# A change to a kernel

A Trainium2 kernel in raw Bass. Each change is traced through the code before it is run; then its result is given, and at the end why.

## The inputs

From the reference program:

~~~python
kernel_name = 'mk_recurrent_d2_jaxref_r8_ce2b8d'
~~~

The reference program's inputs, by name, type and shape:

~~~text
L0_attn_x: float32 [4, 1024, 256]
L0_attn_Wq: float32 [256, 256]
L0_attn_bq: float32 [256]
L0_attn_Bq: float32 [16, 256]
L0_attn_Aq: float32 [256, 16]
L0_attn_Wk: float32 [256, 256]
L0_attn_bk: float32 [256]
L0_attn_Bk: float32 [16, 256]
L0_attn_Ak: float32 [256, 16]
L0_attn_Wv: float32 [256, 256]
L0_attn_bv: float32 [256]
L0_attn_Bv: float32 [16, 256]
L0_attn_Av: float32 [256, 16]
L0_attn_Wo: float32 [256, 256]
L0_attn_bo: float32 [256]
L0_attn_Bo: float32 [16, 256]
L0_attn_Ao: float32 [256, 16]
L0_ffn_gate_w: float32 [32, 256]
L0_ffn_gate_bias: float32 [32]
L0_ffn_fc1_w: float32 [128, 256]
L0_ffn_fc2_w: float32 [256, 128]
L0_ffn_w1: float32 [32, 128, 128]
L0_ffn_w2: float32 [32, 128, 128]
L0_ffn_shared_up_w: float32 [512, 256]
L0_ffn_shared_down_w: float32 [256, 512]
L1_attn_Wq: float32 [2048, 256]
L1_attn_Wk: float32 [2048, 256]
L1_attn_Wv: float32 [2048, 256]
L1_attn_Wo: float32 [256, 2048]
L1_attn_bo: float32 [256]
L1_ffn_w1: float32 [704, 256]
L1_ffn_w2: float32 [704, 256]
L1_ffn_w3: float32 [256, 704]
~~~

## The kernel

This version passes the check below. Parts that the changes do not touch are left out, as marked.

~~~python
from contextlib import ExitStack
import numpy as np
import concourse.bass as bass
from concourse import mybir
F32 = mybir.dt.float32
FR = mybir.dt.float32r
BF16 = mybir.dt.bfloat16
ALU = mybir.AluOpType
ACT = mybir.ActivationFunctionType
AX = mybir.AxisListType
B, L, D = 4, 1024, 256
NTOK = B * L
CH = 512
NCH = NTOK // CH
E = 32
H0, D0 = 16, 16
H1, D1 = 32, 64
FF = 704
EPS = 1e-5
class Chain:
    def __init__(self, sem):
        self.sem, self.n, self.ops = sem, 0, []
    def __call__(self, fn, *waits, inc=True):
        self.ops.append((fn, waits, self.sem if inc else None, 1))
        self.n += inc
        return (self.sem, self.n)
    def dma(self, slot, out, in_, *waits):
        slot.n += 16
        self.ops.append((lambda e: e.dma_start(out, in_), waits, slot.sem, 16))
        return (slot.sem, slot.n)
    def wait(self, *waits):
        self.ops.append((None, waits, None, 0))
    def play(self, eng):
        met = {}
        def need(w):
            if w is None:
                return
            if isinstance(w, list):
                for x in w:
                    need(x)
                return
            sem, value = w
            if met.get(id(sem), 0) < value:
                eng.wait_ge(sem, value)
                met[id(sem)] = value
# ... lines 46 to 53 left out
    def __init__(self, sem):
        self.sem, self.n = sem, 0
class Buf:
    def __init__(self, ap, slot=None):
        self.ap, self.slot, self.free, self.ready = ap, slot, [], []
class Ring:
    def __init__(self, bufs):
        self.bufs, self.at = bufs, 0
    def take(self):
        b = self.bufs[self.at % len(self.bufs)]
        self.at += 1
        return b
class Phase:
    def __init__(self, nc, name):
        self.nc, self.name, self.ctx = nc, name, ExitStack()
        self.count = 0
    def __enter__(self):
        self.ctx.__enter__()
        self.T, self.V, self.S, self.G, self.Q = (
            Chain(self.sem(f"q{x}")) for x in ("pe", "ve", "ac", "po", "sp"))
        return self
    def sem(self, name):
        return self.ctx.enter_context(self.nc.semaphore(f"{self.name}_{name}"))
    def slot(self):
        self.count += 1
        return Slot(self.sem(f"d{self.count}"))
    def sb(self, name, shape, dt=F32):
        return self.ctx.enter_context(self.nc.sbuf_tensor(f"{self.name}_{name}", shape, dt))
    def ring(self, name, n, shape, dt=F32, dma=False):
        return Ring([Buf(self.sb(f"{name}{i}", shape, dt), self.slot() if dma else None) for i in range(n)])
    def play(self):
        with self.nc.Block() as block:
            for on, chain in ((block.sync, self.Q), (block.gpsimd, self.G), (block.scalar, self.S),
                              (block.tensor, self.T), (block.vector, self.V)):
                on(chain.play)
    def __exit__(self, *a):
        return self.ctx.__exit__(*a)
def mm(out, lhsT, rhs, start, stop):
    return lambda e: e.matmul(out, lhsT, rhs, start=start, stop=stop)
def act(out, in_, func, **kw):
    return lambda e: e.activation(out, in_, func, **kw)
def tt(out, a, b, op):
    return lambda e: e.tensor_tensor(out, a, b, op)
def ts(out, a, s1, s2, op0, op1=None):
    if op1 is None:
        return lambda e: e.tensor_scalar(out, a, s1, s2, op0)
    return lambda e: e.tensor_scalar(out, a, s1, s2, op0, op1)
def stt(out, a, s, b, op0, op1):
    return lambda e: e.scalar_tensor_tensor(out=out, in0=a, scalar=s, in1=b, op0=op0, op1=op1)
def copy(out, in_):
    return lambda e: e.tensor_copy(out, in_)
def spread(ap, axis, n):
    x = ap.unsqueeze(axis)
    shape = list(x.shape)
    shape[axis] = n
    return x.broadcast_to(shape)
def tr(out, in_, ident):
    return lambda e: e.transpose(out, in_, ident)
def mm3(T, out, lh, ll, rh, rl, first, last, *waits):
    T(mm(out, lh, rh, first, False), *waits, inc=False)
    T(mm(out, lh, rl, False, False), inc=False)
    return T(mm(out, ll, rh, False, last), inc=last)
def norm(P, M, xt, n, out, st, *waits):
    V, G = P.V, P.G
    stats, mv, var, rstd = st.ap
    now, half_ready = {}, M["half_ready"]
    def sums():
        ms = [V(lambda e, i=i: e.bn_stats(stats[:, i, :], xt[:, i, :]), *waits, st.free) for i in range(n)]
        ms = [V(lambda e, i=i: e.bn_aggr(mv[:, i, :], stats[:, i, :]), ms[i]) for i in range(n)]
        a = V(ts(var[:, 0:n], mv[:, 0:n, 1], EPS, None, ALU.add), ms)
        now["a"] = G(tt(rstd[:, 0:n], var[:, 0:n], M["half"][:, 0:n], ALU.pow), a, half_ready)
    def scale():
        st.free = [V(ts(out[:, i, :], xt[:, i, :], mv[:, i, 0:1], rstd[:, i:i + 1], ALU.subtract, ALU.mult),
                     now["a"]) for i in range(n)]
        return st.free
    return sums, scale
def first_half(nc, A, M, X):
    with Phase(nc, "f") as P:
        T, V, S, G, Q = P.T, P.V, P.S, P.G, P.Q
# ... lines 133 to 142 left out
        qfs = P.ring("qf", 2, [128, CH])
# ... lines 144 to 167 left out
        def load(c):
            b = xts.take()
            b.ready = [Q.dma(b.slot, b.ap[:, :, :], x_t[c], b.free)]
            return b
        def weights():
            def halves(n, part, src, *waits):
                h, l = M[f"{n}_h"][part], M[f"{n}_l"][part]
                a = S(act(h, src, ACT.Copy), *waits)
                return [a, V(tt(l, src, h.bitcast(F32), ALU.subtract), a)]
            al = slice(None)
# ... lines 178 to 199 left out
            def load_experts(k, *waits):
                m_1[k] = Q.dma(sl[k], r_1[k], A["w1T"][:, 8 * k:8 * k + 8, :], *waits)
# ... lines 202 to 207 left out
            def first():
                z = slice(E, 128)
                zs = [V(lambda e, n=n: e.memset(M[n][:, :, z].bitcast(F32), 0.0)) for n in ("wg_h", "wg_l")]
                got["wg"] = [zs, halves("wg", (al, al, slice(0, E)), r_f[:, :, 128:160], m_b)]
                got["wf"] = halves("wf", (al, al, al), r_f[:, :, 0:128], m_b)
                yTs.bufs[0].free = got["wg"][1] + got["wf"]
                got["bqk"] = [V(ts(M["bqk"][:, 0, :], bk[:, 0, :], 0.25, None, ALU.mult), m_b),
                              V(copy(M["bqk"][:, 1, :], bk[:, 1, :]), m_b)]
# ... lines 216 to 238 left out
            def shared_w():
                got["ws"] = halves("ws", (al, al, al), r_s, m_s)
                hss.bufs[0].free = got["ws"] + hss.bufs[0].free
            def experts(k):
                got[k] = halves("w1", (al, slice(8 * k, 8 * k + 8), al), r_1[k], m_1[k])
                b = hss.bufs[place[k][0]]
                b.free = b.free + got[k]
                if k == 1:
                    load_experts(3, got[1])
# ... lines 248 to 250 left out
        got = {}
# ... lines 252 to 254 left out
        def do_front(c):
# ... lines 256 to 268 left out
            xr = []
            def begin():
                f["ms"] = scale()
            def turn(k):
                pb = misc.take()
                for i in range(4):
                    m = T(tr(pb.ap[:, i * 128:(i + 1) * 128], xt.ap[:, i, k * 128:(k + 1) * 128], ident[:, :]),
                          f["ms"], got["w"], pb.free)
                xt.free = [m]
                a = S(act(xh.ap[:, k, :], pb.ap, ACT.Copy), m, xh.free)
                v = V(tt(xl.ap[:, k, :], pb.ap, xh.ap[:, k, :].bitcast(F32), ALU.subtract), a, xl.free)
                pb.free = [v]
                xr.extend([a, v])
            def gate():
                pb = misc.take()
                for k in range(2):
                    m = mm3(T, pb.ap, M["wg_h"][:, k, :], M["wg_l"][:, k, :], xh.ap[:, k, :], xl.ap[:, k, :],
                            k == 0, k == 1, list(xr), pb.free, got["wg"])
                sT = scT.take()
                a = S(act(sT.ap[:, :], pb.ap[0:E, :], ACT.Sigmoid), m, sT.free)
                pb.free = [a]
                f["sT"] = (sT, a)
            def gate_turn():
                sT, a = f["sT"]
                pb = misc.take()
                for i in range(4):
                    m = T(tr(pb.ap[:, i * E:(i + 1) * E], sT.ap[:, i * 128:(i + 1) * 128], ident[0:E, 0:E]),
                          a, pb.free)
                sT.free = [m]
                f["v"] = V(copy(sc.ap[:, :, :], pb.ap[:, 0:4 * E].rearrange("p (i e) -> p i e", e=E)), m, sc.free)
                pb.free = [f["v"]]
            def latent():
                pb = misc.take()
                for k in range(2):
                    m = mm3(T, pb.ap, M["wf_h"][:, k, :], M["wf_l"][:, k, :], xh.ap[:, k, :], xl.ap[:, k, :],
                            k == 0, k == 1, pb.free, got["wf"])
                a = S(act(lh.ap[:, :], pb.ap, ACT.Copy), m, lh.free)
                v2 = V(tt(ll.ap[:, :], pb.ap, lh.ap[:, :].bitcast(F32), ALU.subtract), a, ll.free)
                pb.free = [v2]
                f["lat"] = [a, v2]
            def qk(n, h):
                pb = misc.take()
                o = slice(n * 256 + h * 128, n * 256 + (h + 1) * 128)
                for k in range(2):
                    m = mm3(T, pb.ap, M["wqkv_h"][:, k, o], M["wqkv_l"][:, k, o], xh.ap[:, k, :],
                            xl.ap[:, k, :], k == 0, k == 1, pb.free, got["qk"[n]])
                qf, r1, aa = qfs.take(), r1s.take(), aas.take()
                a = S(act(qf.ap[:, :], pb.ap, ACT.Identity, bias=M["bqk"][:, n, h:h + 1]), m, qf.free, got["bqk"])
                pb.free = [a]
                v1 = V(copy(aa.ap[:, 0, :], qf.ap[:, :]), a, aa.free)
                g1 = G(tt(r1.ap[:, :], qf.ap[:, :], aa.ap[:, 0, :], ALU.subtract), v1, r1.free)
                qf.free = [g1]
                f["qk", n, h] = (r1, aa, v1, g1)
            def qk_rest(n, h):
                r1, aa, v1, g1 = f["qk", n, h]
                v3 = V(copy(aa.ap[:, 1, :], r1.ap[:, :]), g1)
                g2 = G(tt(aa.ap[:, 2, :], r1.ap[:, :], aa.ap[:, 1, :], ALU.subtract), v3)
                r1.free = [g2]
                dst = X["qk"][n, :, h * 128:(h + 1) * 128, c * CH:(c + 1) * CH].rearrange("s p t -> p s t")
                q = Q.dma(aa.slot, dst, aa.ap[:, :, :], v1, v3, g2)
                aa.free = [q]
                stores.append(q)
            def values(j):
                pb = misc.take()
                va = vas.take()
                vm = []
                for i in range(2):
                    t = slice((2 * j + i) * 128, (2 * j + i + 1) * 128)
                    for k in range(2):
                        m = mm3(T, pb.ap[:, i * 256:(i + 1) * 256], xh.ap[:, k, t], xl.ap[:, k, t],
                                M["wqkv_h"][:, k, 512:768], M["wqkv_l"][:, k, 512:768], k == 0, k == 1, pb.free,
                                got["v"])
                for i in range(2):
                    vm.append(V(tt(va.ap[:, i, :, 0:16],
                                   pb.ap[:, i * 256:(i + 1) * 256].rearrange("p (h d) -> p h d", d=16),
                                   M["bvb"][:, :].rearrange("p (h d) -> p h d", d=16), ALU.add),
                                m, va.free, va.ready, got["b"]))
                pb.free = vm
                dst = X["v"][c * CH + j * 256:c * CH + (j + 1) * 256, :].rearrange("(i p) f -> p i f", p=128)
                q = Q.dma(va.slot, dst, va.ap[:, :, :, :].rearrange("p i h d -> p i (h d)"), vm, va.ready)
                va.free = [q]
                stores.append(q)
# ... lines 351 to 363 left out
            def groups():
                v = f["v"]
                m = V(tt(g["sb_"][:, :, :], sc.ap[:, :, :], spread(M["gbb"][:, :], 1, 4), ALU.add),
                      v, gate_free[0])
                tops = [V(lambda e, i=i, j=j: e.max(g["m8"][:, 4 * i + j, :], g["sb_"][:, i, 8 * j:8 * j + 8]),
                          m, gate_free[0]) for i in range(4) for j in range(4)]
                f["tops"] = tops
            def chosen():
# ... lines 372 to 377 left out
                C = lambda n: g["cc"][:, :, n]
                W = lambda n: g["wn"][:, :, n]
# ... lines 380 to 392 left out
            def eight():
                a = f["a"]
                b_ = V(ts(g["nb"][:, :, :], g["sel"][:, :, :], -1.0, 1e30, ALU.add, ALU.mult), a)
                gr = lambda k: g[k][:, :, :].rearrange("p i (j s) -> p i j s", s=8)
                a = V(tt(gr("mk"), gr("sb_"), spread(g["sel"][:, :, :], 3, 8), ALU.mult), a)
                a = V(tt(gr("mk2"), gr("mk"), spread(g["nb"][:, :, :], 3, 8), ALU.add), a, b_)
                ts8 = [V(lambda e, i=i: e.max(g["t8"][:, i, :], g["mk2"][:, i, :]), a) for i in range(4)]
                rps = [V(lambda e, i=i: e.match_replace(out=g["rp"][:, i, :], in_to_replace=g["t8"][:, i, :],
                                                        in_values=g["mk2"][:, i, :], imm_value=-3e38), ts8[i])
                       for i in range(4)]
                f["rps"] = rps
            def weigh():
                rps = f["rps"]
                a = V(ts(g["tk"][:, :, :], g["rp"][:, :, :], -2e38, None, ALU.is_le), rps)
                a = V(tt(g["ww"][:, :, :], sc.ap[:, :, :], g["tk"][:, :, :], ALU.mult), a)
                sc.free = [a]
                b_ = V(lambda e: e.tensor_reduce(g["sm"][:, :], g["ww"][:, :, :], AX.X, ALU.add), a)
                b_ = V(lambda e: e.reciprocal(g["rc"][:, :], g["sm"][:, :]), b_)
                a = V(stt(cw.ap[:, :, :], g["ww"][:, :, :], 2.5, spread(g["rc"][:, :], 2, E),
                          ALU.mult, ALU.mult), b_, cw.free)
                gate_free[0] = [a]
                f["cw"] = a
# ... lines 415 to 425 left out
            def up(e):
                pb = hb.take()
                m = mm3(T, pb.ap, M["w1_h"][:, e, :], M["w1_l"][:, e, :], lh.ap[:, :], ll.ap[:, :], True, True,
                        pb.free, f["lat"], got[e // 8])
                rl, sq = rls.take(), sqs.take()
                a = S(act(rl.ap[:, :], pb.ap, ACT.Relu), m, rl.free)
                pb.free = [a]
                a = S(act(sq.ap[:, :], rl.ap[:, :], ACT.Square), a, sq.free)
                rl.free = [a]
                sq.ready = [a]
                return sq, m
# ... lines 437 to 463 left out
            def turn():
                y = f["y"]
                pb = misc.take()
                for i in range(4):
                    m = T(tr(pb.ap[:, i * 128:(i + 1) * 128], y.ap[:, i, :], ident[:, :]), f["ym"], pb.free)
                y.free = [m]
                yT = yTs.take()
                a = S(act(yT.ap[:, :], pb.ap, ACT.Copy), m, yT.free)
                pb.free = [a]
                f["yT"] = (yT, a)
# ... lines 474 to 526 left out
def first_attention(nc, A, M, X):
    QP = (0, 0, 1, 1, 0, 2)
    KP = (0, 1, 0, 1, 2, 0)
    KS, KX = 96, 99
    with Phase(nc, "a") as P:
        T, V, S, G, Q = P.T, P.V, P.S, P.G, P.Q
# ... lines 533 to 537 left out
        def spare():
            return pv_[1 - turn[0]]
# ... lines 540 to 581 left out
            def piece(j, t, h):
                pb = sb_.take()
                m = T(mm(pb.ap, q6.ap[0:KS, half, j, t * 128:(t + 1) * 128], k6.ap[0:KS, j, h * CH:(h + 1) * CH],
                         True, True), q6.ready, k6.ready, pb.free)
                v = V(lambda e: e.tensor_reduce(mx.ap[:, j * 4 + t, h:h + 1], pb.ap, AX.X, ALU.max, negate=True),
                      m, mx.free)
                pb.free = [v]
                got.append(v)
            def both():
                v = V(tt(nm.ap[:, :], mx.ap[:, :, 0], mx.ap[:, :, 1], ALU.min), got, nm.free)
                mx.free = nm.ready = [v]
# ... lines 593 to 611 left out
        def finish(b, half, oT, ready, place):
            out = []
            def load_x(t):
                xb = xbs.take()
                xb.ready = [Q.dma(xb.slot, xb.ap[:, :], A["x"][b * L + t * 128:b * L + (t + 1) * 128, :], xb.free)]
                return xb
# ... lines 618 to 632 left out
            def two(t):
                xb, av, v = hold[t]
                pb = place()
                for k in range(2):
                    m = T(tr(pb.ap[:, k * 128:(k + 1) * 128], av.ap[:, k * 128:(k + 1) * 128], ident[:, :]),
                          v, pb.free)
                av.free = [m]
                aT = aTs.take()
                a = S(act(aT.ap[:, :, :], pb.ap[:, 0:256].rearrange("p (k t) -> p k t", k=2), ACT.Copy), m, aT.free)
                pb.free = [a]
                hold[t] = [xb, aT, a]
# ... lines 644 to 699 left out
        oT, done = oTs.take(), [[], []]
# ... lines 701 to 737 left out
def gate_network(nc, A, M, X):
    with Phase(nc, "n") as P:
        T, V, S, G, Q = P.T, P.V, P.S, P.G, P.Q
        ps, ident = M["ps"], M["ident"]
        fq = [P.sb(f"fq{i}", [128, 2, 768], FR) for i in range(2)]
        f3 = P.sb("f3", [128, 6, 256], FR)
        raw = [P.sb(f"raw{i}", [128, 2, 768]) for i in range(2)] + [P.sb("raw3", [128, 6, 256])]
# ... lines 745 to 786 left out
        def do_front(c):
# ... lines 788 to 792 left out
            front[c] = (xh, xl, xr)
            def begin():
                f["ms"] = scale()
            def turn(k):
# ... lines 797 to 813 left out
        def do_body(c, side):
# ... lines 815 to 817 left out
            for n in range(6):
# ... lines 819 to 822 left out
                for f in range(2):
                    pb = ab.take()
                    for k in range(2):
                        T(mm(pb.ap, fq[f][:, k, o], xh.ap[:, k, :], k == 0, False), xr, wq, pb.free, inc=False)
                        m = T(mm(pb.ap, fq[f][:, k, o], xl.ap[:, k, :], False, k == 1), inc=k == 1)
                    pa.append((pb, m))
                sg, hf = sgs.take(), hfs.take()
                a = S(act(sg.ap[:, :], pa[0][0].ap, ACT.Sigmoid), pa[0][1], sg.free)
                pa[0][0].free = [a]
                v = V(tt(hf.ap[:, :], pa[1][0].ap, sg.ap[:, :], ALU.mult), a, pa[1][1], hf.free)
                pa[1][0].free = sg.free = [v]
                a = S(act(h_.ap[:, n, :], hf.ap[:, :], ACT.Copy), v, h_.free)
                v = V(tt(l_.ap[:, n, :], hf.ap[:, :], h_.ap[:, n, :].bitcast(F32), ALU.subtract), a, l_.free)
                hf.free = [v]
                hm += [a, v]
            xh.free, xl.free = [m, xh.store], [m, xl.store]
            return h_, l_, hm
        def do_tail(c, h_, l_, hm):
            for j in range(2):
# ... lines 842 to 848 left out
                sg, gq = sgs.take(), gqs.take()
                a = S(act(sg.ap[:, :], pb.ap, ACT.Sigmoid), m, sg.free)
                v = V(tt(gq.ap[:, :, :].rearrange("p i d -> p (i d)"), pb.ap, sg.ap[:, :], ALU.mult), a, gq.free)
                pb.free = sg.free = [v]
                r = c * CH + j * 256
# ... lines 854 to 856 left out
            h_.free = l_.free = [m]
        order = list(range(2, NCH)) + [0, 1]
        for n, ps_ in do_front(order[0]).items():
            for p in ps_:
                p()
        prev = None
        for i, c in enumerate(order):
            side = do_front(order[i + 1]) if i + 1 < NCH else {}
            now = (c, *do_body(c, side))
            if prev:
# ... lines 867 to 871 left out
def second_attention(nc, A, M, X, out):
    NP = H1 // 2
    NQ = L // 128
    with Phase(nc, "b") as P:
        T, V, S, G, Q = P.T, P.V, P.S, P.G, P.Q
        ps, ident = M["ps"], M["ident"]
        bank = [Buf(ps[:, i, :]) for i in range(8)]
        s_ = Ring(bank[0:3])
        pj = Ring(bank[3:5])
        t_ = Ring(bank[5:7])
        o_ = Ring(bank[7:8])
        cos, sin = P.sb("cos", [128, L]), P.sb("sin", [128, L])
        bob = P.sb("bob", [128, 256])
        maskf = P.sb("maskf", [128, 128])
        mask = P.sb("mask", [128, 128], BF16)
        identb = P.sb("identb", [128, 128], BF16)
        x = Buf((M["xh"], M["xl"]), P.slot())
        raws = P.ring("raw", 2, [128, 2, 256], dma=True)
        whs = P.ring("wh", 2, [128, 2, 256], FR)
        wls = P.ring("wl", 2, [128, 2, 256], FR)
        vraws = P.ring("vraw", 1, [128, 2, 256], dma=True)
        vhs = P.ring("vh", 1, [128, 2, 256], FR)
        vls = P.ring("vl", 1, [128, 2, 256], FR)
        qfs = P.ring("qf", 2, [128, L])
        rts = P.ring("rt", 2, [128, L])
        for r in rts.bufs:
            r.slots = [P.slot(), P.slot()]
        qps = Ring([Buf([P.sb(f"qp{n}{i}", [128, L], FR) for n in "hl"]) for i in range(2)])
        kds = Ring([Buf([P.sb(f"kd{n}{i}", [128, 2, L], FR) for n in "hl"]) for i in range(2)])
        vvs = P.ring("vv", 2, [128, NQ, 256])
        pps = P.ring("pp", 5, [128, 2, 256])
        pts = P.ring("pt", 4, [128, 4, 128])
        gps = P.ring("gp", 4, [128, L])
        oT = P.sb("oT", [128, NP // 2, L])
        oT_free = [[[], []] for _ in range(NP // 2)]
        wos = P.ring("wo", 1, [128, NP // 2, 256], dma=True)
        nms = P.ring("nm", 8, [128, 2])
        sms = P.ring("sm", 8, [128, 2])
        rcs = P.ring("rc", 8, [128, 2])
        gxs = P.ring("gx", 1, [128, 3, 256], dma=True)
        s1s = P.ring("s1", 1, [128, 256])
        s2s = P.ring("s2", 1, [128, 256])
        fos = P.ring("fo", 2, [128, 256], dma=True)
        c0 = P.slot()
        Q.dma(c0, cos[:, :], A["cos"])
        Q.dma(c0, sin[:, :], A["sin"])
        Q.dma(c0, maskf[:, :], A["mask"])
        mc = Q.dma(c0, bob[:, :], A["bo1"].partition_broadcast(128))
        mk = [V(copy(mask[:, :], maskf[:, :]), mc), V(copy(identb[:, :], ident[:, :]))]
        kz = []
        for b in kds.bufs:
            for k in b.ap:
                kz += [V(lambda e, k=k: e.memset(k[0:64, 1, :].bitcast(F32), 0.0)),
                       V(lambda e, k=k: e.memset(k[64:128, 0, :].bitcast(F32), 0.0))]
        for b in pps.bufs:
            b.ready = [G(lambda e, b=b: e.memset(b.ap[:, :, 0:64], 0.0))]
        stores = []
        w_qk = {n: A[f"W1{n}T"].rearrange("(c p) o -> p c o", p=128) for n in "qkv"}
        wo_t = A["W1oT"].rearrange("(n p) o -> p n o", p=128)
        def load_x(b):
            for s in range(2):
                m = Q.dma(x.slot, x.ap[s][:, :, :].bitcast(F32),
                          X["xT"][s, :, :, b * L:(b + 1) * L].rearrange("k p t -> p k t"), x.used)
            x.ready = [m]
        def load_w(p):
            r = raws.take()
            Q.dma(r.slot, r.ap[:, :, 0:128], w_qk["q"][:, :, p * 128:(p + 1) * 128], r.free)
            m = Q.dma(r.slot, r.ap[:, :, 128:256], w_qk["k"][:, :, p * 128:(p + 1) * 128], r.free)
            return split_w(r, whs.take(), wls.take(), m)
        def load_v(p):
            r = vraws.take()
            m = Q.dma(r.slot, r.ap[:, :, :], w_qk["v"][:, :, p * 128:(p + 2) * 128], r.free)
            return split_w(r, vhs.take(), vls.take(), m)
        def split_w(r, h, l, m):
            h.ready = []
            r.free = []
            def high():
                h.ready.append(S(act(h.ap[:, :, :], r.ap[:, :, :], ACT.Copy), m, h.free))
            def low(k):
                a = G(tt(l.ap[:, k, :], r.ap[:, k, :], h.ap[:, k, :].bitcast(F32), ALU.subtract), h.ready[0], l.free)
                r.free.append(a)
                h.ready.append(a)
            return h, l, [high, lambda: low(0), lambda: low(1)]
        def values(x, vw, vv, j):
            vh, vl = vw
            xh, xl = x.ap
            pb = pj.take()
            t = slice(j * 128, (j + 1) * 128)
            for k in range(2):
                m = mm3(T, pb.ap[:, 0:256], xh[:, k, t], xl[:, k, t], vh.ap[:, k, :], vl.ap[:, k, :],
                        k == 0, k == 1, x.ready, vh.ready, pb.free)
            a = S(act(vv.ap[:, j, :], pb.ap[:, 0:256], ACT.Copy), m, vv.free)
            pb.free = [a]
            vv.ready.append(a)
            vh.free = vl.free = x.used = [m]
        def project(x, w, res):
            h, l = w
            xh, xl = x.ap
            def qk(n, f, half):
                pb = pj.take()
                o = slice(n * 128, (n + 1) * 128)
                t = slice(half * CH, (half + 1) * CH)
                for k in range(2):
                    m = mm3(T, pb.ap, h.ap[:, k, o], l.ap[:, k, o], xh[:, k, t], xl[:, k, t], k == 0, k == 1,
                            x.ready, h.ready, pb.free)
                a = S(act(f.ap[:, t], pb.ap, ACT.Copy, scale=1.0 if n else 0.125), m, f.free)
                pb.free = [a]
                h.free = l.free = x.used = [m]
                rt = f.rt
                for i in range(4):
                    j = i ^ 1
                    rt.got[half] = Q.dma(rt.slots[half], rt.ap[32 * i:32 * i + 32, t], f.ap[32 * j:32 * j + 32, t],
                                         a, rt.free)
            def rope(n, f, half):
                rt = f.rt
                t = slice(half * CH, (half + 1) * CH)
                g = G(tt(rt.ap[:, t], rt.ap[:, t], sin[:, t], ALU.mult), rt.got[half], mc)
                v = V(tt(f.ap[:, t], f.ap[:, t], cos[:, t], ALU.mult), rt.got[half], mc)
                f.add[half] = [g, v]
            def add(n, f, half):
                rt = f.rt
                t = slice(half * CH, (half + 1) * CH)
                if half == 0:
                    f.to = (kds if n else qps).take()
                    f.to.ready = [[], []]
                    res["qk"[n]] = f.to
                a = V(tt(f.ap[:, t], f.ap[:, t], rt.ap[:, t], ALU.add), f.add[half])
                h = f.to.ap[0]
                if n == 0:
                    f.high[half] = [S(act(h[:, t], f.ap[:, t], ACT.Copy), a, f.to.free)]
                else:
                    f.high[half] = [S(act(h[64 * i:64 * i + 64, i, t], f.ap[64 * i:64 * i + 64, t], ACT.Copy), a,
                                      f.to.free) for i in range(2)]
                if half:
                    rt.free = [a]
            def low(n, f, half):
                t = slice(half * CH, (half + 1) * CH)
                h, l = f.to.ap
                if n == 0:
                    m = [G(tt(l[:, t], f.ap[:, t], h[:, t].bitcast(F32), ALU.subtract), f.high[half], f.to.free)]
                else:
                    m = [V(tt(l[64 * i:64 * i + 64, i, t], f.ap[64 * i:64 * i + 64, t],
                              h[64 * i:64 * i + 64, i, t].bitcast(F32), ALU.subtract), f.high[half], f.to.free)
                         for i in range(2)]
                f.to.ready[half] = f.high[half] + m
                f.done += f.to.ready[half]
                if half:
                    f.free = f.done
            fq, fk = qfs.take(), qfs.take()
            for f in (fq, fk):
                f.rt, f.add, f.high, f.done = rts.take(), [None, None], [None, None], []
                f.rt.got = [None, None]
            return [[lambda: qk(0, fq, 0)],
                    [lambda: qk(0, fq, 1)],
                    [lambda: rope(0, fq, 0), lambda: qk(1, fk, 0)],
                    [lambda: add(0, fq, 0), lambda: rope(0, fq, 1), lambda: qk(1, fk, 1)],
                    [lambda: low(0, fq, 0), lambda: add(0, fq, 1), lambda: rope(1, fk, 0)],
                    [lambda: low(0, fq, 1), lambda: add(1, fk, 0), lambda: rope(1, fk, 1)],
                    [lambda: low(1, fk, 0), lambda: add(1, fk, 1)],
                    [lambda: low(1, fk, 1)]]
        class Unit:
            pass
        def local_unit(b, p, i, res):
            u = Unit()
            q, kd, vv = res["q"], res["k"], res["vv"]
            v_in = list(vv.ready)
            qk_in = [r for z in (q, kd) for half in z.ready[:i // 4 + 1] for r in half]
            lo = max(0, 128 * i - 64)
            n = 128 * (i + 1) - lo
            half = p % 2
            chunks = [c for c in (0, 1) if i + c > 0]
            def first():
                pb = s_.take()
                sc = pb.ap[:, 0:2 * n].rearrange("p (h k) -> p h k", h=2)
                mm3(T, sc, *(z[:, i * 128:(i + 1) * 128] for z in q.ap), *(z[:, :, lo:lo + n] for z in kd.ap),
                    True, False, qk_in, kz, pb.free)
                m = T(mm(sc[:, :, n - 128:n], identb[:, :], spread(mask[:, :], 1, 2), False, True), mk)
                q.free = kd.free = [m]
                nm, sm = nms.take(), sms.take()
                v = V(lambda e: e.tensor_reduce(nm.ap[:, :], sc, AX.X, ALU.max, negate=True), m, nm.free)
                u.pp = pp = pps.take()
                es = [S(act(pp.ap[:, h, 256 - n:256], sc[:, h, :], ACT.Exp, bias=nm.ap[:, h:h + 1],
                            accum_out=sm.ap[:, h:h + 1]), v, pp.free, sm.free, pp.ready) for h in range(2)]
                pb.free = nm.free = es
                u.es, u.sm = es, sm
            def second():
                rc, sm, pp = rcs.take(), u.sm, u.pp
                v = V(lambda e: e.reciprocal(rc.ap[:, :], sm.ap[:, :]), u.es, rc.free)
                sm.free = [v]
                u.norm = [G(ts(pp.ap[:, h, 256 - n:256], pp.ap[:, h, 256 - n:256], rc.ap[:, h:h + 1], 1.0,
                               ALU.mult, ALU.mult), v) for h in range(2)]
                rc.free = u.norm
            def third():
                pp = u.pp
                pb = t_.take()
                for h in range(2):
                    for c in chunks:
                        at = (2 * c + h) * 128
                        m = T(tr(pb.ap[:, at:at + 128], pp.ap[:, h, c * 128:(c + 1) * 128], ident[:, :]),
                              u.norm, pp.ready, pb.free)
                pp.free = [m]
                u.pt = pt = pts.take()
                at = 256 * chunks[0]
                v = V(copy(pt.ap[:, :, :].rearrange("p a b -> p (a b)")[:, at:512], pb.ap[:, at:512]), m, pt.free)
                pb.free = [v]
                pt.ready = [v]
            def fourth():
# ... lines 1079 to 1081 left out
                for c in chunks:
                    for h in range(2):
                        m = T(mm(po.ap[64 * h:64 * h + 64, (i % 4) * 128:(i % 4 + 1) * 128],
                                 vv.ap[:, i - 1 + c, half * 128 + 64 * h:half * 128 + 64 * h + 64],
                                 u.pt.ap[:, 2 * c + h, :], c == chunks[0], c == 1),
                              u.pt.ready, v_in, po.free)
                u.pt.free = [m]
                if i == NQ - 1:
                    vv.free = [m]
                if i % 4 == 3:
                    evac(p, i // 4, po, m)
            u.stages = (first, second, third, fourth)
            return u
        def evac(p, half, po, m):
            sl = p % (NP // 2)
            a = S(act(oT[:, sl, half * CH:(half + 1) * CH], po.ap, ACT.Copy), m, oT_free[sl][half])
            po.free = [a]
            oT_ready[half].append(a)
        def global_unit(b, p, i, h, res):
            u = Unit()
            q, kd, vv = res["q"], res["k"], res["vv"]
# ... lines 1103 to 1127 left out
            def second():
                rc, sm, pp = rcs.take(), u.sm, u.pp
                v = V(lambda e: e.reciprocal(rc.ap[:, 0:1], sm.ap[:, 0:1]), u.es, rc.free)
                sm.free = [v]
                u.norm = [G(ts(pp.ap[:, 0:n], pp.ap[:, 0:n], rc.ap[:, 0:1], 1.0, ALU.mult, ALU.mult), v)]
                rc.free = u.norm
            def third():
                pp = u.pp
                u.pt = []
                for w in range(0, i + 1, 4):
                    pb = t_.take()
                    e = min(i + 1, w + 4)
                    for c in range(w, e):
                        m = T(tr(pb.ap[:, (c - w) * 128:(c - w + 1) * 128], pp.ap[:, c * 128:(c + 1) * 128],
                                 ident[:, :]), u.norm, pb.free)
                    pt = pts.take()
# ... lines 1144 to 1147 left out
                    pt.ready = [v]
                pp.free = [m]
            def fourth():
                if i % 4 == 0 and h == 0:
                    local_unit.o = o_.take()
                po = local_unit.o
                for c in range(i + 1):
                    at = (p % 2) * 128 + 64 * h
                    m = T(mm(po.ap[64 * h:64 * h + 64, (i % 4) * 128:(i % 4 + 1) * 128],
                             vv.ap[:, c, at:at + 64], u.pt[c // 4].ap[:, c % 4, :], c == 0, c == i),
                          u.pt[c // 4].ready, v_in, po.free)
                    u.pt[c // 4].free = [m]
                if i == NQ - 1 and h == 1:
                    vv.free = [m]
                if i % 4 == 3 and h == 1:
                    evac(p, i // 4, po, m)
            u.stages = (first, second, third, fourth)
# ... lines 1165 to 1167 left out
        def outputs(b, half):
            wo = wos.take()
            wo.ready = [Q.dma(wo.slot, wo.ap[:, :, :], wo_t[:, half * 8:half * 8 + 8, :], wo.free)]
            def piece(t):
# ... lines 1172 to 1178 left out
                pb = pj.take()
                ready = oT_ready[t // 4][-NP // 2:]
                for n in range(8):
                    m = T(mm(pb.ap[:, 0:256], oT[:, n, t * 128:(t + 1) * 128], wo.ap[:, n, :], n == 0, n == 7),
# ... lines 1183 to 1187 left out
                if not half:
                    v = V(tt(fo.ap[:, :], pb.ap[:, 0:256], bob[:, :], ALU.add), m, mc, fo.free)
                    pb.free = [v]
                    fo.free = [Q.dma(fo.slot, part, fo.ap[:, :], v, gxs.bufs[0].free)]
# ... lines 1192 to 1194 left out
                v = V(tt(s1.ap[:, :], pb.ap[:, 0:256], gx.ap[:, 2, :], ALU.add), m, gm, s1.free)
                pb.free = [v]
                v = V(tt(s2.ap[:, :], s1.ap[:, :], gx.ap[:, 0, :], ALU.mult), v, s2.free)
                s1.free = [v]
                v = V(tt(fo.ap[:, :], s2.ap[:, :], gx.ap[:, 1, :], ALU.add), v, fo.free)
                s2.free = gx.free = [v]
                fo.free = [Q.dma(fo.slot, out_d[r, :], fo.ap[:, :], v)]
                stores.append(fo.free[0])
            return [[lambda t=t: piece(t)] for t in range(8)]
        out_d = out
        parts = []
        turns = [(b, p) for b in range(B) for p in range(NP)]
        vw = load_v(0)
        w = load_w(0)
        for f in vw[2] + w[2]:
            f()
        res = {"vv": vvs.take()}
        res["vv"].ready = []
        work = project(x, w[:2], res)
        for i in range(8):
            for f in work[i]:
                f()
            values(x, vw[:2], res["vv"], i)
        w = load_w(1)
        for f in w[2]:
            f()
        vw = load_v(2)
        pipe = []
        side = []
        def step(unit, more):
            if unit is not None:
                unit.stages[0]()
            pipe.insert(0, unit)
            for f in more:
                f()
            for at, stage in ((1, 1), (3, 2), (4, 3)):
                if len(pipe) > at and pipe[at] is not None:
                    pipe[at].stages[stage]()
            del pipe[5:]
        for n, (b, p) in enumerate(turns):
            if p < NP - 1:
                units = [local_unit(b, p, i, res) for i in range(NQ)]
            else:
                units = [global_unit(b, p, i, h, res) for i in range(NQ) for h in range(2)]
            nxt = None
            work = [[] for _ in range(8)]
            if n + 1 < len(turns):
                nxt = dict(res)
                work = project(x, w[:2], nxt)
                if n + 2 < len(turns):
                    w = load_w(turns[n + 2][1])
                    work[6] += w[2][0:2]
                    work[7] += w[2][2:3]
                if p % 2 == 0 and n + 2 < len(turns):
                    vn = vvs.take()
                    vn.ready = []
                    work[0] += vw[2][0:2]
                    work[1] += vw[2][2:3]
                if p < NP - 2:
                    for i in range(4):
                        work[4 + i].append(lambda i=i, vn=vn, vw=vw: values(x, vw[:2], vn, p % 2 * 4 + i))
                elif p == NP - 2 and b + 1 < B:
                    work[4].append(lambda: load_x(b + 1))
                if p % 2:
                    nxt["vv"] = vn
            if len(units) > 8:
                later = [[lambda i=i, vn=vn, vw=vw: values(x, vw[:2], vn, i)] if nxt else [] for i in range(8)]
                work = [z for i in range(8) for z in (work[i], later[i])]
            for i, unit in enumerate(units):
                more = list(work[i])
                if side:
                    more += side.pop(0)
                step(unit, more)
            if p in (NP // 2 - 1, NP - 1):
                side = outputs(b, p // (NP // 2))
                if n + 1 == len(turns):
                    for z in side:
                        step(None, z)
            if nxt is not None:
                res = nxt
                if p % 2 and n + 3 < len(turns):
                    vw = load_v(turns[n + 3][1])
        Q.wait(*stores)
        P.play()
def build(nc, A, out):
    X = {
        "qk": nc.dram_tensor("qk_parts", [2, 3, 256, NTOK], BF16).ap(),
        "v": nc.dram_tensor("v_rows", [NTOK, H0 * 32], F32).ap(),
        "xT": nc.dram_tensor("xT_parts", [2, 2, 128, NTOK], F32).ap(),
        "x1": nc.dram_tensor("x1_rows", [NTOK, D], F32).ap(),
        "g2": nc.dram_tensor("g2_rows", [NTOK, D], F32).ap(),
        "part": nc.dram_tensor("part_rows", [L, D], F32).ap(),
    }
    with ExitStack() as ctx:
        def sb(name, shape, dt=F32):
            return ctx.enter_context(nc.sbuf_tensor(name, shape, dt))
        M = {
            "ps": ctx.enter_context(nc.psum_tensor("ps", [128, 8, 512], F32)),
            "ident": sb("ident", [128, 128]),
            "half": sb("half", [128, 8]),
# ... lines 1295 to 1297 left out
        with ExitStack() as c0:
            M["g"] = c0.enter_context(nc.sbuf_tensor("g", [128, 32, 256], F32))
            M["wo"] = c0.enter_context(nc.sbuf_tensor("wo", [128, 2, 256], F32))
            M["bob"] = c0.enter_context(nc.sbuf_tensor("bob", [128, 256], F32))
            with ExitStack() as c1:
                def sb1(name, shape, dt=F32):
                    return c1.enter_context(nc.sbuf_tensor(name, shape, dt))
# ... lines 1305 to 1324 left out
def tail_only(nc, A, out):
    X = {
        "xT": nc.dram_tensor("xT_parts", [2, 2, 128, NTOK], F32).ap(),
        "x1": nc.dram_tensor("x1_rows", [NTOK, D], F32).ap(),
        "part": nc.dram_tensor("part_rows", [L, D], F32).ap(),
        "g2": nc.dram_tensor("g2_rows", [NTOK, D], F32).ap(),
    }
    with ExitStack() as ctx:
        M = {
            "ps": ctx.enter_context(nc.psum_tensor("ps", [128, 8, 512], F32)),
            "ident": ctx.enter_context(nc.sbuf_tensor("ident", [128, 128], F32)),
            "xh": ctx.enter_context(nc.sbuf_tensor("xh", [128, 2, L], FR)),
            "xl": ctx.enter_context(nc.sbuf_tensor("xl", [128, 2, L], FR)),
            "half": ctx.enter_context(nc.sbuf_tensor("half", [128, 8], F32)),
        }
        with ExitStack() as c0:
            M["g"] = c0.enter_context(nc.sbuf_tensor("g", [128, 32, 256], F32))
# ... lines 1342 to 1350 left out
def dump(nc, M, out):
    with Phase(nc, "z") as P:
        sl = P.slot()
        P.Q.wait(P.Q.dma(sl, out.rearrange("(n p) d -> p n d", p=128), M["g"][:, :, :]))
        P.play()
STOP = 0
def layout(inputs):
    def t(a):
        return np.ascontiguousarray(np.asarray(a).T)
# ... lines 1360 to 1385 left out
    cos, sin = np.cos(ang), np.sin(ang)
# ... lines 1387 to 1391 left out
def kernel(**inputs):
    from concourse import bacc
    from concourse.bass_utils import run_bass_kernel_spmd
    nc = bacc.Bacc("TRN2", target_bir_lowering=False, num_devices=1)
    arrays, A = {}, {}
    for name, a in layout(inputs).items():
        arrays[f"in_{name}"] = a
        A[name] = nc.dram_tensor(f"in_{name}", a.shape, mybir.dt.from_np(a.dtype), kind="ExternalInput").ap()
    out = nc.dram_tensor("out_0", (NTOK, D), F32, kind="ExternalOutput").ap()
    build(nc, A, out)
    r = run_bass_kernel_spmd(nc, [arrays], core_ids=[0])
    return r.results[0]["out_0"].reshape(B, L, D)
~~~

## The check

Each version is built for the chip and then run in the instruction-level simulator with its race detector on. The run must end, and the outputs must be finite and agree with the reference within bounds. A version can fail by a data race, a semaphore race, a deadlock, NaN or inf, wrong values, a read of memory that it has not written, or a refusal by the build. The simulator fills memory that was never written with NaN and refuses most reads of bytes that still belong to an earlier tile. The race detector takes semaphore waits and drains, with what follows from them, as order. Queue order serves between TensorE's matmuls and transposes, except in the row-tile case below; on another engine it does not order a compute instruction's write after an earlier compute instruction's read, whatever the distance. It also counts as data races, when nothing orders them, two engines on one PSUM bank and 32-partition quadrant, reads included; two matmuls from different row tiles of one tiling mode into one bank and quadrant; and two Pool instructions in which different Q7 cores both read or both write the same 16 partitions, the cores being counted from each operand's start partition. A wait on an engine's compute instruction covers its earlier compute instructions. Most reads of SBUF or PSUM bytes last written under another tensor's name are refused, padding included.

## Change 1, to the kernel above

~~~diff
--- before.py
+++ after.py
@@ -886,20 +886,20 @@
         mask = P.sb("mask", [128, 128], BF16)
         identb = P.sb("identb", [128, 128], BF16)
         x = Buf((M["xh"], M["xl"]), P.slot())
-        raws = P.ring("raw", 2, [128, 2, 256], dma=True)
+        raws = P.ring("raw", 1, [128, 2, 256], dma=True)
         whs = P.ring("wh", 2, [128, 2, 256], FR)
         wls = P.ring("wl", 2, [128, 2, 256], FR)
         vraws = P.ring("vraw", 1, [128, 2, 256], dma=True)
         vhs = P.ring("vh", 1, [128, 2, 256], FR)
         vls = P.ring("vl", 1, [128, 2, 256], FR)
-        qfs = P.ring("qf", 2, [128, L])
+        qfs = P.ring("qf", 3, [128, L])
         rts = P.ring("rt", 2, [128, L])
         for r in rts.bufs:
             r.slots = [P.slot(), P.slot()]
         qps = Ring([Buf([P.sb(f"qp{n}{i}", [128, L], FR) for n in "hl"]) for i in range(2)])
         kds = Ring([Buf([P.sb(f"kd{n}{i}", [128, 2, L], FR) for n in "hl"]) for i in range(2)])
         vvs = P.ring("vv", 2, [128, NQ, 256])
-        pps = P.ring("pp", 5, [128, 2, 256])
+        pps = P.ring("pp", 4, [128, 2, 256])
         pts = P.ring("pt", 4, [128, 4, 128])
         gps = P.ring("gp", 4, [128, L])
         oT = P.sb("oT", [128, NP // 2, L])
@@ -964,71 +964,74 @@
             pb.free = [a]
             vv.ready.append(a)
             vh.free = vl.free = x.used = [m]
+        class Part:
+            pass
         def project(x, w, res):
             h, l = w
             xh, xl = x.ap
             def qk(n, f, half):
+                if half == 0:
+                    f.raw, f.rt = qfs.take(), rts.take()
+                    f.got, f.add, f.high, f.done = [None, None], [None, None], [None, None], []
                 pb = pj.take()
                 o = slice(n * 128, (n + 1) * 128)
                 t = slice(half * CH, (half + 1) * CH)
                 for k in range(2):
                     m = mm3(T, pb.ap, h.ap[:, k, o], l.ap[:, k, o], xh[:, k, t], xl[:, k, t], k == 0, k == 1,
                             x.ready, h.ready, pb.free)
-                a = S(act(f.ap[:, t], pb.ap, ACT.Copy, scale=1.0 if n else 0.125), m, f.free)
+                src, rt = f.raw.ap, f.rt
+                a = S(act(src[:, t], pb.ap, ACT.Copy, scale=1.0 if n else 0.125), m, f.raw.free)
                 pb.free = [a]
                 h.free = l.free = x.used = [m]
-                rt = f.rt
                 for i in range(4):
                     j = i ^ 1
-                    rt.got[half] = Q.dma(rt.slots[half], rt.ap[32 * i:32 * i + 32, t], f.ap[32 * j:32 * j + 32, t],
-                                         a, rt.free)
+                    f.got[half] = Q.dma(rt.slots[half], rt.ap[32 * i:32 * i + 32, t], src[32 * j:32 * j + 32, t],
+                                        a, rt.free)
             def rope(n, f, half):
-                rt = f.rt
                 t = slice(half * CH, (half + 1) * CH)
-                g = G(tt(rt.ap[:, t], rt.ap[:, t], sin[:, t], ALU.mult), rt.got[half], mc)
-                v = V(tt(f.ap[:, t], f.ap[:, t], cos[:, t], ALU.mult), rt.got[half], mc)
+                g = G(tt(f.rt.ap[:, t], f.rt.ap[:, t], sin[:, t], ALU.mult), f.got[half], mc)
+                v = V(tt(f.raw.ap[:, t], f.raw.ap[:, t], cos[:, t], ALU.mult), f.got[half], mc)
                 f.add[half] = [g, v]
             def add(n, f, half):
-                rt = f.rt
+                src, rt = f.raw.ap, f.rt
                 t = slice(half * CH, (half + 1) * CH)
                 if half == 0:
                     f.to = (kds if n else qps).take()
                     f.to.ready = [[], []]
                     res["qk"[n]] = f.to
-                a = V(tt(f.ap[:, t], f.ap[:, t], rt.ap[:, t], ALU.add), f.add[half])
+                a = V(tt(src[:, t], src[:, t], rt.ap[:, t], ALU.add), f.add[half])
                 h = f.to.ap[0]
                 if n == 0:
-                    f.high[half] = [S(act(h[:, t], f.ap[:, t], ACT.Copy), a, f.to.free)]
+                    f.high[half] = [S(act(h[:, t], src[:, t], ACT.Copy), a, f.to.free)]
                 else:
-                    f.high[half] = [S(act(h[64 * i:64 * i + 64, i, t], f.ap[64 * i:64 * i + 64, t], ACT.Copy), a,
+                    f.high[half] = [S(act(h[64 * i:64 * i + 64, i, t], src[64 * i:64 * i + 64, t], ACT.Copy), a,
                                       f.to.free) for i in range(2)]
+                f.to.ready[half] = list(f.high[half])
                 if half:
                     rt.free = [a]
-            def low(n, f, half):
+            def low(n, f, half, i=0):
+                src = f.raw.ap
                 t = slice(half * CH, (half + 1) * CH)
                 h, l = f.to.ap
                 if n == 0:
-                    m = [G(tt(l[:, t], f.ap[:, t], h[:, t].bitcast(F32), ALU.subtract), f.high[half], f.to.free)]
+                    m = G(tt(l[:, t], src[:, t], h[:, t].bitcast(F32), ALU.subtract), f.high[half], f.to.free)
                 else:
-                    m = [V(tt(l[64 * i:64 * i + 64, i, t], f.ap[64 * i:64 * i + 64, t],
-                              h[64 * i:64 * i + 64, i, t].bitcast(F32), ALU.subtract), f.high[half], f.to.free)
-                         for i in range(2)]
-                f.to.ready[half] = f.high[half] + m
-                f.done += f.to.ready[half]
-                if half:
-                    f.free = f.done
-            fq, fk = qfs.take(), qfs.take()
-            for f in (fq, fk):
-                f.rt, f.add, f.high, f.done = rts.take(), [None, None], [None, None], []
-                f.rt.got = [None, None]
-            return [[lambda: qk(0, fq, 0)],
-                    [lambda: qk(0, fq, 1)],
-                    [lambda: rope(0, fq, 0), lambda: qk(1, fk, 0)],
-                    [lambda: add(0, fq, 0), lambda: rope(0, fq, 1), lambda: qk(1, fk, 1)],
-                    [lambda: low(0, fq, 0), lambda: add(0, fq, 1), lambda: rope(1, fk, 0)],
-                    [lambda: low(0, fq, 1), lambda: add(1, fk, 0), lambda: rope(1, fk, 1)],
-                    [lambda: low(1, fk, 0), lambda: add(1, fk, 1)],
-                    [lambda: low(1, fk, 1)]]
+                    m = V(tt(l[64 * i:64 * i + 64, i, t], src[64 * i:64 * i + 64, t],
+                             h[64 * i:64 * i + 64, i, t].bitcast(F32), ALU.subtract), f.high[half], f.to.free)
+                f.to.ready[half].append(m)
+                f.done.append(m)
+                if half and i == n:
+                    f.raw.free = f.done
+            fq, fk = Part(), Part()
+            return ([[lambda: qk(1, fk, 0)], [lambda: qk(1, fk, 1)]],
+                    [[lambda: qk(0, fq, 0), lambda: rope(1, fk, 0)],
+                     [lambda: qk(0, fq, 1), lambda: rope(1, fk, 1)],
+                     [lambda: add(1, fk, 0), lambda: rope(0, fq, 0)],
+                     [lambda: add(1, fk, 1), lambda: rope(0, fq, 1)],
+                     [lambda: add(0, fq, 0), lambda: low(1, fk, 0, 0)],
+                     [lambda: add(0, fq, 1), lambda: low(1, fk, 0, 1), lambda: low(0, fq, 0)],
+                     [lambda: low(1, fk, 1, 0), lambda: low(0, fq, 1)],
+                     [lambda: low(1, fk, 1, 1)]])
         class Unit:
             pass
         def local_unit(b, p, i, res):
@@ -1204,20 +1207,25 @@
         out_d = out
         parts = []
         turns = [(b, p) for b in range(B) for p in range(NP)]
+        def ready(i):
+            h, l, pieces = load_w(turns[i][1])
+            res = {}
+            return pieces, res, *project(x, (h, l), res)
+        w = [ready(0)]
         vw = load_v(0)
-        w = load_w(0)
-        for f in vw[2] + w[2]:
+        for f in w[0][0] + vw[2]:
             f()
-        res = {"vv": vvs.take()}
-        res["vv"].ready = []
-        work = project(x, w[:2], res)
-        for i in range(8):
-            for f in work[i]:
+        res = w[0][1]
+        vn = res["vv"] = vvs.take()
+        vn.ready = []
+        for i, z in enumerate(w[0][2] + w[0][3]):
+            for f in z:
                 f()
-            values(x, vw[:2], res["vv"], i)
-        w = load_w(1)
-        for f in w[2]:
-            f()
+            if i >= 2:
+                values(x, vw[:2], vn, i - 2)
+        w = ready(1)
+        for z in w[0] + [f for z in w[2] for f in z]:
+            z()
         vw = load_v(2)
         pipe = []
         side = []
@@ -1238,13 +1246,16 @@
                 units = [global_unit(b, p, i, h, res) for i in range(NQ) for h in range(2)]
             nxt = None
             work = [[] for _ in range(8)]
+            begin = []
             if n + 1 < len(turns):
-                nxt = dict(res)
-                work = project(x, w[:2], nxt)
+                nxt, begin, work = w[1], (w[2] if p == NP - 1 else []), w[3]
                 if n + 2 < len(turns):
-                    w = load_w(turns[n + 2][1])
-                    work[6] += w[2][0:2]
-                    work[7] += w[2][2:3]
+                    w = ready(n + 2)
+                    work[2] += w[0][0:2]
+                    work[3] += w[0][2:3]
+                    if p != NP - 2:
+                        work[6] += w[2][0]
+                        work[7] += w[2][1]
                 if p % 2 == 0 and n + 2 < len(turns):
                     vn = vvs.take()
                     vn.ready = []
@@ -1252,14 +1263,14 @@
                     work[1] += vw[2][2:3]
                 if p < NP - 2:
                     for i in range(4):
-                        work[4 + i].append(lambda i=i, vn=vn, vw=vw: values(x, vw[:2], vn, p % 2 * 4 + i))
+                        work[2 + i].append(lambda i=i, vn=vn, vw=vw: values(x, vw[:2], vn, p % 2 * 4 + i))
                 elif p == NP - 2 and b + 1 < B:
-                    work[4].append(lambda: load_x(b + 1))
-                if p % 2:
-                    nxt["vv"] = vn
+                    work[2].append(lambda: load_x(b + 1))
+                nxt["vv"] = vn if p % 2 else res["vv"]
             if len(units) > 8:
                 later = [[lambda i=i, vn=vn, vw=vw: values(x, vw[:2], vn, i)] if nxt else [] for i in range(8)]
-                work = [z for i in range(8) for z in (work[i], later[i])]
+                work = [[f for z in begin for f in z]] + [z for i in range(8) for z in (work[i], later[i])]
+                work = work[:15] + [work[15] + work[16]]
             for i, unit in enumerate(units):
                 more = list(work[i])
                 if side:
~~~

### Trace

1. The hunks in diff order.
   - `raws` 2 to 1, `qfs` 2 to 3, `pps` 5 to 4: SBUF ring sizes.
   - `project`: `Part` objects; `qfs` and `rts` taken inside `qk`; the DMA marks move to `f.got`; `low` is cut into single pieces; the returned schedule is in two lists (k matmuls first, then the rest).
   - Prologue: `ready(i)` loads weights and builds the project lists; `values` is called from trip 2.
   - Main loop: `begin`, weight pieces at `work[2]`/`work[3]`, next-next k matmuls at `work[6]`/`work[7]`, `values` at `work[2 + i]` instead of `work[4 + i]`, `load_x` at `work[2]`, `nxt["vv"]` set on every turn, and a 17-to-16 fold for the global turn.

2. Space. `qf` adds one [128, 1024] F32, 4096 bytes per partition. `raw` gives back 2*256*4 = 2048 and `pp` 2*256*4 = 2048. The net is 0 bytes.

3. `raws` with one slot. Does the next DMA wait on the readers of the former weights? `load_w` passes the old `r.free` object, then `split_w` makes a new list. In turn n, `ready(n+2)` follows the pieces of n+1, run at steps 2 and 3 of turn n-1, whose `r.free.append(a)` filled the old list twice. Each `low` waits on `h.ready[0]`, the ScalarE read. In the prologue, `ready(1)` follows `w[0][0]`. The reuse is ordered.

4. `qfs` with three slots. The takes run fk0 r0, fq0 r1, fk1 r2, fq1 r0, fk2 r1, fq2 r2. fq1 takes r0 at step 0 of the turn after fk0's `low(1, fk, 1, 1)` at step 7, which sets `f.raw.free`. fk2 takes r1 at step 6, a turn after fq0's last `low`. The lows wait on `f.high`, the highs on the add, the add on rope, and rope on `f.got[half]`, so the DMA read of `src` is covered as well. This closes.

5. `rts` with two slots: k always takes rt0 and q rt1. `rt.free = [a]` for k is set at step 3, before the next k take at step 6; for q at step 5, before step 0. Each half has its own semaphore, four DMAs add 64, and the last mark is the full total. The next four wait for `rt.free`, which follows that total.

6. `pps` with four slots. A buffer taken at step s gets `pp.free = [m]` in `third` at s+3, and the next take is at s+4. The zeros in columns 0:64 are kept, because the local writes start at 256-192 = 64. This closes.

7. `f.to.ready`: `add` puts the highs in and `low` appends. Units of the next turn are built after step 7, when k has all four lows and q both. `kds` and `qps` free marks come from stage 0, which for the former user is a whole turn old. Closed by `q.free = kd.free = [m]`.

8. `x` reload. At p = 14 (NP = 16), `load_x` is the last item of step 2, and the last use of x is `qk(0, fq, 1)` at step 1. The k matmuls of the new batch are held back by `if p != NP - 2` and run in `begin` at p = 15, with `x.ready`. The fold gives 15 + 1 = 16 entries for 16 units. This is in order.

9. `vv` reuse, now two steps earlier. Is `vv.free` up to date when `values` captures it? In `step`, `more` runs before the later stages, and `fourth` belongs to pipe index 4. A local unit 7 (step 7) reaches `fourth` at step 11, that is step 3 of the next turn, after that turn's step-3 `more`. The former placement, step 4, came after it. Steps 2 and 3 come before it, so `vv.free` still holds the mark of the turn before.

10. Local case. At an even p, `vn` is the buffer of the pair that has just ended. At step 2, `values` j=0 writes chunk 0; units 6 and 7 have their `fourth` outstanding. They read `vv.ap[:, i - 1 + c, ...]`, chunks 5, 6 and 6, 7. The ScalarE write waits on the `values` matmul m, and a wait on TensorE covers its earlier instructions, units 0 to 5 included. Chunks 0 to 3 are not read by what remains. The stale mark does no harm here.

11. Global case, turn n = 15 to n = 16 (b = 1, p = 0). Turn 14 takes the other slot for the new batch's values; turn 16 takes again, and with two slots gets the buffer that global turn 15 read. Unit (7, h=0) is step 14 of turn 15, so its `fourth` is at step 2 of turn 16. Unit (7, h=1) gets there at step 3. Both read `vv.ap[:, c, at:at + 64]` for c in 0..7.

12. Step 2 of turn 16 now holds `values(x, vw[:2], vn, 0)`: six matmuls, then `S(act(vv.ap[:, 0, :], ...), m, vv.free)`. `vv.free` is the mark left by turn 14, since turn 15's comes only under `if i == NQ - 1 and h == 1`, emitted at step 3. So the ScalarE write of chunk 0 waits on its own matmul, which TensorE issues before the `fourth` of (7, 0). Nothing makes the write wait for that read.

13. Might the read be made to wait for the write? The `fourth` of (7, 0) waits on `u.pt[c // 4].ready` (VectorE copies emitted at step 1), `v_in` (a copied list of old marks) and an old `po.free`. Between them on TensorE are the output piece of `side`, in the other `pj` bank, and the `third` of (7, 1); the printed waits there are VectorE or GpSimd marks from before the act. Parts of `piece` are left out, but its `pb.free` is a VectorE mark. No wait on the new act appears, so the pair is unordered.

14. The next step is worse. `side` also takes a `pj` buffer per step, so `values` j=1 at step 3 takes the bank of j=0 and waits for its act. The `fourth` of (7, 1), behind it, then reads chunk 0 already overwritten with batch 1 values. Wrong values would follow as well.

15. Other `values` places: at p = 15 the target buffer was last used by pair 12/13, whose last `fourth` is at step 3 of turn 14. Closed. `nxt["vv"]` on even turns repeats the current buffer, as needed.

16. Forecast: space, rings, weights and the x reload hold. The moved `values` at `work[2 + i]` lets ScalarE overwrite `vv` chunk 0 with no order against the last global unit's matmuls, at the first batch change and on every schedule. The race detector should meet this before the outputs are compared; wrong values rank second.

Verdict before the run: it fails with a data race (chance of passing: 4 in 100).

### Result

The version failed with a data race.

~~~text
RaceCondition: Single-core race (core 0)
WRITE(b_vv1) without proper synchronization with prior op READ(b_vv1) which is PE instruction #9520, but this WRITE is only synchronized with PE instructions through #9503.
Prior Instruction I-35162 :  PE Matmult out=[dt.float32@ps_set+3968:[[4096, 64], [1, 128]]] in=[dt.float32@b_pt0_set:[[512, 128], [1, 128]], dt.float32@b_vv1_set+128:[[2048, 128], [1, 64]]] start_tensor_calc=True stop_tensor_calc=False tile_size=(128, 64) tile_position=(0, 0)  update:S[b_qpe]++1
Current Instruction I-28928 : ACT Activation wait:S[b_qpe]>=1392 out=[dt.float32@b_vv1_set:[[2048, 128], [1, 256]]] in=[dt.float32@ps_set+1536:[[4096, 128], [1, 256]], 0, 1, 0] func=ActivationFunctionType.Copy  update:S[b_qac]++1
~~~

## Trying a fix

Steps 11 and 12 found it: the prior READ, `b_vv1_set+128` into `ps_set+3968`, is unit (7, h=0)'s chunk-0 matmul, PE #9520; the ACT write from `ps_set+1536` waits only for `b_qpe` 1392, covering PE through #9503. At `p == 0`, `values` must follow step 3.

~~~diff
--- before.py
+++ after.py
@@ -1264,5 +1264,5 @@
                 if p < NP - 2:
                     for i in range(4):
-                        work[2 + i].append(lambda i=i, vn=vn, vw=vw: values(x, vw[:2], vn, p % 2 * 4 + i))
+                        work[(2 if p else 4) + i].append(lambda i=i, vn=vn, vw=vw: values(x, vw[:2], vn, p % 2 * 4 + i))
                 elif p == NP - 2 and b + 1 < B:
                     work[2].append(lambda: load_x(b + 1))
~~~

At `p == 0` the four `values` calls now run at steps 4 to 7, after the last global `fourth` at step 3 has set `vv.free`. Other turns keep the early place, where the chunks differ or the buffer is already free. Steps 6 and 7 then take one more `pj` bank, but every wait still names an earlier emitted instruction, so no deadlock should follow. Space is unchanged. A second fault behind the first remains the main risk. Chance of passing: 92 in 100.

The patched version passed the check.

The run confirms the cause and the patch for the checker; the patched version was not run on a chip. It cures the fault: at `p == 0` the refill takes `vv.free` after the last `fourth` has set it. Given up is the earlier place on those four turns, at b = 0 without need, since no global turn precedes it. The other turns keep theirs, and the printed code shows no further place to mend.

## Why change 1 failed

The deciding rule comes from the code and the message: the write must wait for the earlier reader. The Trainium skill (architecture page) says engines run in parallel, ordered only by semaphores. Before the change, `work[4 + i]` put the refill after the step that renews the mark. A chip would be harmed (not run): the step-3 `values` matmul waits for the activation, so the `fourth` of (7, h=1), behind it on TensorE, reads chunk 0 overwritten.

The trace in hindsight. The forecast of the trace was right; steps 11 and 12 decided it. One false step: step 7, "which for the former user is a whole turn old". The former user's last `first` is at its final step, and the next `add(1, fk, 0)` comes at step 2 of a local turn, three steps later; the mark still stands. Step 13 rested on left-out lines of `piece` and of `global_unit`, where `v_in` is set; the message, with the read as the prior operation, settles that neither waited for the other. Step 14's wrong values were not reached in the run; the patched version lacks that placement, since `values` at `p == 0` begins at step 4. Step 16's "the last global unit's matmuls" is not exact: the unordered read is that of (7, h=0), the unit before the last, and by step 14 the last unit's read is ordered after the write. The pass also bears out, for the checker, that rings, weights and the `x` reload hold.

To carry over. When a buffer's refill is moved to an earlier step of a software pipeline, compare the step at which the refill captures `free` with the step at which the last reader's late stage sets it, separately for each kind of unit and across turn boundaries. Where the captured mark is older, the refill is safe only if the readers still to come leave its bytes alone, as in step 10, or if another wait makes it follow them.
